# A change to a kernel

A Trainium2 kernel in Tile for eight cores. Each change is traced through the code before it is run; then its result is given, and at the end why.

## The inputs

From the reference program:

~~~python
kernel_name = 'mk_conv_seq_d1_conv_nchw512_372756'
_drawn_inputs = setup_float32
def setup_float32(seed: int = 0):
    np.random.seed(seed)
    _w = jnp.asarray
    def _rec_inputs():
        import jax
        import jax.numpy as jnp
        _gk = jax.random.key(0)
        x = 7.22e-05 + 1 * jax.random.normal(jax.random.fold_in(_gk, 1), (16, 512, 32, 32), jnp.float32)
        return x
    x = _rec_inputs()
    def _L0_conv_setup():
        import jax, jax.numpy as jnp
        import numpy as np
        NUM_GROUPS = 32
        EPS = 1e-06
        NUM_HEADS = 8
        def group_norm32(x, gamma, beta):
            b, c, h, w = x.shape
            xf = x.astype(jnp.float32).reshape(b, NUM_GROUPS, -1)
            mean = xf.mean(axis=-1, keepdims=True)
            var = xf.var(axis=-1, keepdims=True)
            xn = ((xf - mean) * jax.lax.rsqrt(var + EPS)).reshape(b, c, h, w)
            xn = xn * gamma[None, :, None, None] + beta[None, :, None, None]
            return xn.astype(x.dtype)
        key = jax.random.key(0)
        ks = jax.random.split(key, 4)
        b, c, h, w = (16, 512, 32, 32)
        x = jax.random.normal(ks[0], (b, c, h, w), dtype=jnp.float32)
        w_qkv = jax.random.normal(ks[1], (3 * c, c), dtype=jnp.float32) * (1.0 / np.sqrt(c))
        b_qkv = jnp.zeros((3 * c,), dtype=jnp.float32)
        w_proj = jax.random.normal(ks[2], (c, c), dtype=jnp.float32) * (1.0 / np.sqrt(c))
        b_proj = jnp.zeros((c,), dtype=jnp.float32)
        gamma = jnp.ones((c,), dtype=jnp.float32)
        beta = jnp.zeros((c,), dtype=jnp.float32)
        return {'x': x, 'w_qkv': w_qkv, 'b_qkv': b_qkv, 'w_proj': w_proj, 'b_proj': b_proj, 'gamma': gamma, 'beta': beta}
    _L0_conv_all = _L0_conv_setup()
    _L0_conv_in = {k: v for k, v in _L0_conv_all.items() if k in ('w_qkv', 'b_qkv', 'w_proj', 'b_proj', 'gamma', 'beta', )}
    del _L0_conv_all
    return {
        "x": x,
        "L0_conv_w_qkv": _L0_conv_in["w_qkv"],
        "L0_conv_b_qkv": _L0_conv_in["b_qkv"],
        "L0_conv_w_proj": _L0_conv_in["w_proj"],
        "L0_conv_b_proj": _L0_conv_in["b_proj"],
        "L0_conv_gamma": _L0_conv_in["gamma"],
        "L0_conv_beta": _L0_conv_in["beta"],
    }
def setup_float32(seed=0):
    import zlib
    import numpy as np
    out = dict(_drawn_inputs(seed))
    spreads = {'L0_conv_b_qkv': (0.0, 0.1),
     'L0_conv_b_proj': (0.0, 0.1),
     'L0_conv_gamma': (1.0, 0.2),
     'L0_conv_beta': (0.0, 0.1)}
    factors = {}
    for name, (base, spread) in spreads.items():
        noise = np.random.default_rng([zlib.crc32(name.encode()), seed]).standard_normal(out[name].shape)
        drawn = base * np.exp(spread * noise) if base else spread * noise
        out[name] = jnp.asarray(drawn.astype(out[name].dtype))
    for name, factor in factors.items():
        out[name] = (out[name] * factor).astype(out[name].dtype)
    return out
def setup_inputs():
    return {k: jnp.asarray(v).astype(jnp.bfloat16) for k, v in setup_float32(0).items()}
~~~

## The kernel

This version passes the check below.

~~~python
import concourse.bass as bass
import concourse.tile as tile
from concourse import mybir
from concourse.masks import make_identity
from concourse.libnrt import PhysicalAddress
from concourse.kernels.custom_comms.operand import get_peer_info
BF = mybir.dt.bfloat16
F32 = mybir.dt.float32
ACT = mybir.ActivationFunctionType
OP = mybir.AluOpType
ET = mybir.EngineType
L2P = {PhysicalAddress.from_phys(p).to_logical(): PhysicalAddress.from_phys(p) for p in range(128)}
NB = 2
NT = 4
HW = 1024
SCALE = 0.125
CYC = 3
RZ_LO = 1e-30
RZ_HI = 1e30
EPS = 1e-6
SLICES = {0: [(0, 512), (512, 512)], 1: [(0, 512), (512, 256), (768, 256)]}
def input_shard_spec():
    return {"x": (("core_a", "core_b", "hbm"), None, None, None)}
class Step:
    __slots__ = ("b", "si", "n0", "ns", "pair", "ms", "unit")
class Unit:
    __slots__ = ("b", "si", "n0", "ns", "pair", "steps", "idx", "ptiles")
def build_units():
    units = []
    for b in range(NB):
        combos = []
        for si, (n0, ns) in enumerate(SLICES[b]):
            for pair in range(4):
                combos.append((si, n0, ns, pair))
        for si, n0, ns, pair in combos:
            u = Unit()
            u.b, u.si, u.n0, u.ns, u.pair, u.idx = b, si, n0, ns, pair, len(units)
            u.steps = []
            u.ptiles = {}
            units.append(u)
    steps = []
    for u in units:
        per = 512 // u.ns
        for m0 in range(0, 8, per):
            s = Step()
            s.b, s.si, s.n0, s.ns, s.pair, s.unit = u.b, u.si, u.n0, u.ns, u.pair, u
            s.ms = list(range(m0, m0 + per))
            u.steps.append(len(steps))
            steps.append(s)
    return units, steps
def kernel(tc, ins, outs):
    nc = tc.nc
    out = outs[0]
    x, wqkv, bqkv = ins["x"], ins["L0_conv_w_qkv"], ins["L0_conv_b_qkv"]
    wproj, bproj = ins["L0_conv_w_proj"], ins["L0_conv_b_proj"]
    gamma, beta = ins["L0_conv_gamma"], ins["L0_conv_beta"]
    units, steps = build_units()
    pieces = [(b, si, n0, ns) for b in range(NB) for si, (n0, ns) in enumerate(SLICES[b])]
    LAST = pieces[-1][:2]
    parts = [(p[0], p[1], p[3], c0, c1) for p in pieces for c0, c1 in ([(0, 2), (2, 4)] if p[0] == 1 else [(0, 4)])]
    NEAR = [(1, 2, 3), (4, 5, 6, 7)]
    land = {}
    for b, si, ns, c0, c1 in parts:
        for g in range(2):
            land[b, si, c0, g] = nc.dram_tensor(f"land_{b}_{si}_{c0}_{g}", [len(NEAR[g]), (c1 - c0) * 128, ns], BF)
    redo = [nc.dram_tensor(f"redo_{b}", [8, 512, HW], BF) for b in range(NB)]
    from contextlib import ExitStack
    with ExitStack() as st:
        def pool(name, bufs=1, **kw):
            return st.enter_context(tc.tile_pool(name=name, bufs=bufs, **kw))
        const = pool("const")
        psS = pool("psS", 3, space=bass.MemoryType.PSUM)
        psM = pool("psM", 2, space=bass.MemoryType.PSUM)
        ppool = pool("ppool", 34)
        work = pool("work", 2)
        opool = pool("opool", 3)
        xs = [const.tile([128, NT, HW], BF, name=f"x{b}") for b in range(NB)]
        xn = [const.tile([128, NT, HW], BF, name=f"xn{b}") for b in range(NB)]
        wT = const.tile([128, NT, 1536], BF, name="wT")
        wpT = const.tile([128, NT, 512], BF, name="wpT")
        qk = [[const.tile([128, 2, HW], BF, name=f"qk{b}_{p}") for p in range(4)] for b in range(NB)]
        vv = [[const.tile([128, 8, 65], BF, name=f"v{b}_{m}") for m in range(8)] for b in range(NB)]
        ident = const.tile([128, 128], BF, name="ident")
        gmat = const.tile([128, 128], F32, name="gmat")
        par = const.tile([24, 128], BF, name="par")
        parT = const.tile([128, 24], F32, name="parT")
        bvb = const.tile([128, 512], BF, name="bvb")
        rzall = const.tile([128, 128], F32, name="rzall")
        def xsrc(b, t):
            return x[b, t * 128:(t + 1) * 128].rearrange("p h w -> p (h w)")
        for t in range(NT):
            nc.sync.dma_start(out=xs[0][:, t], in_=xsrc(0, t))
        nc.gpsimd.dma_start(out=par[0:4], in_=gamma.rearrange("(t p) -> t p", p=128))
        nc.gpsimd.dma_start(out=par[4:8], in_=beta.rearrange("(t p) -> t p", p=128))
        nc.gpsimd.dma_start(out=par[8:12], in_=bproj.rearrange("(t p) -> t p", p=128))
        nc.gpsimd.dma_start(out=par[12:24], in_=bqkv.rearrange("(t p) -> t p", p=128))
        for k in range(NT):
            nc.sync.dma_start(out=wT[:, k, 0:1024], in_=wqkv[0:1024, k * 128:(k + 1) * 128], transpose=True)
        for k in range(NT):
            nc.sync.dma_start(out=wT[:, k, 1024:1536], in_=wqkv[1024:1536, k * 128:(k + 1) * 128], transpose=True)
        for k in range(NT):
            nc.sync.dma_start(out=wpT[:, k, :], in_=wproj[:, k * 128:(k + 1) * 128], transpose=True)
        nc.sync.dma_start(out=bvb[:], in_=bqkv[1024:1536].rearrange("(a n) -> a n", a=1).to_broadcast([128, 512]))
        nc.sync.dma_start(out=xs[1][:], in_=x[1].rearrange("(t p) h w -> p t (h w)", p=128))
        st.enter_context(tc.manual_schedule(engines={ET.PE, ET.DVE, ET.Activation, ET.Pool}))
        make_identity(nc, ident[:])
        nc.gpsimd.memset(gmat[:], 1.0 / 16)
        nc.gpsimd.affine_select(out=gmat[:].rearrange("p (g j) -> p g j", j=16), in_=gmat[:].rearrange("p (g j) -> p g j", j=16),
                                pattern=[[-16, 8], [0, 16]], compare_op=OP.is_ge, fill=0.0, base=0, channel_multiplier=1)
        nc.gpsimd.affine_select(out=gmat[:].rearrange("p (g j) -> p g j", j=16), in_=gmat[:].rearrange("p (g j) -> p g j", j=16),
                                pattern=[[16, 8], [0, 16]], compare_op=OP.is_ge, fill=0.0, base=15, channel_multiplier=-1)
        for b in range(NB):
            for m in range(8):
                nc.gpsimd.memset(vv[b][m][:, :, 64:65], 1.0)
        def mm_tile(shape, dtype, name):
            return psM.tile(shape, dtype, name=name, tag="mm")
        wm = const.tile([128, 512], BF, name="wm")
        nc.vector.memset(wm[:], 0.0)
        epst = const.tile([128, 1], F32, name="epst")
        nc.vector.memset(epst[:], EPS)
        sq = const.tile([128, 1], F32, name="sq")
        nc.scalar.activation(sq[:], epst[:], ACT.Sqrt)
        def warm(n):
            wps = mm_tile([128, 512], F32, "wps")
            for i in range(n):
                nc.tensor.matmul(wps[:], wm[:, 0:128], wm[:], start=True, stop=True)
        warm(24)
        ptp = mm_tile([128, 24], BF, "ptp")
        nc.tensor.transpose(ptp[:], par[:], ident[0:24, 0:24])
        gT, bT, bpT, bqT = parT[:, 0:4], parT[:, 4:8], parT[:, 8:12], parT[:, 12:24]
        st2s = [const.tile([128, NT + 1, 2], F32, name=f"st2_{b}") for b in range(NB)]
        abt = [const.tile([128, 2, NT], F32, name=f"ab{b}") for b in range(NB)]
        def stat_tiles(b, halves):
            bss = {}
            for t, hs in halves:
                bss[t] = work.tile([128, 2, 6], F32, name=f"bs{t}")
                for h in hs:
                    nc.vector.bn_stats(bss[t][:, h], xs[b][:, t, h * 512:(h + 1) * 512])
            for t, hs in halves:
                nc.vector.bn_aggr(st2s[b][:, t], bss[t][:, 0:len(hs)].rearrange("p a f -> p (a f)"))
            for t, hs in halves:
                mt = st2s[b][:, t, 0:1]
                nc.vector.scalar_tensor_tensor(st2s[b][:, t, 1:2], mt, mt, st2s[b][:, t, 1:2], op0=OP.mult, op1=OP.add)
                if len(hs) == 1:
                    nc.vector.tensor_scalar(st2s[b][:, t], st2s[b][:, t], 0.5, None, op0=OP.mult)
        def stat_act(b, t, col, lo):
            junk = work.tile([128, HW], BF, name="junk")
            src = xs[b][:, t, lo:HW]
            nc.scalar.activation(junk[:, lo:HW], src, ACT.Identity, scale=1.0 / HW, accum_out=st2s[b][:, col, 0:1])
            nc.scalar.activation(junk[:, lo:HW], src, ACT.Square, scale=1.0 / 32, accum_out=st2s[b][:, col, 1:2])
        def stat_fin(b):
            st2 = st2s[b]
            gp = mm_tile([128, NT, 2], F32, "gp")
            nc.tensor.matmul(gp[:].rearrange("p t k -> p (t k)"), gmat[:], st2[:, 0:NT].rearrange("p t k -> p (t k)"), start=True, stop=(b == 1))
            if b == 0:
                nc.tensor.matmul(gp[:, NT - 1], gmat[:], st2[:, NT], start=False, stop=True)
            gs = work.tile([128, NT, 2], F32, name="gs")
            nc.vector.tensor_copy(gs[:], gp[:])
            var = work.tile([128, NT], F32, name="var")
            nc.vector.tensor_tensor(var[:], gs[:, :, 0], gs[:, :, 0], op=OP.mult)
            nc.vector.tensor_tensor(var[:], gs[:, :, 1], var[:], op=OP.subtract)
            rstd = work.tile([128, NT], F32, name="rstd")
            if b == 0:
                nc.vector.tensor_scalar(var[:], var[:], 0.0, None, op0=OP.max)
                nc.scalar.activation(rstd[:], var[:], ACT.Sqrt, bias=epst[:])
                nc.vector.reciprocal(rstd[:], rstd[:])
            else:
                nc.vector.tensor_scalar(var[:], var[:], 0.0, EPS, op0=OP.max, op1=OP.add)
                ri = rstd[:].bitcast(mybir.dt.int32)
                nc.vector.tensor_scalar(ri, var[:].bitcast(mybir.dt.int32), 1, None, op0=OP.logical_shift_right)
                nc.vector.tensor_scalar(ri, ri, -1, 0x5F3759DF, op0=OP.mult, op1=OP.add)
                tmp = work.tile([128, NT], F32, name="tmp")
                for _ in range(3):
                    nc.gpsimd.tensor_tensor(tmp[:], rstd[:], rstd[:], op=OP.mult)
                    nc.gpsimd.tensor_tensor(tmp[:], tmp[:], var[:], op=OP.mult)
                    nc.gpsimd.tensor_scalar(tmp[:], tmp[:], -0.5, 1.5, op0=OP.mult, op1=OP.add)
                    nc.gpsimd.tensor_tensor(rstd[:], rstd[:], tmp[:], op=OP.mult)
            a, bb = abt[b][:, 0], abt[b][:, 1]
            eng = nc.vector if b == 0 else nc.gpsimd
            eng.tensor_tensor(a, rstd[:], gT, op=OP.mult)
            eng.tensor_tensor(bb, gs[:, :, 0], a, op=OP.mult)
            eng.tensor_tensor(bb, bT, bb, op=OP.subtract)
        def xnorm(b, t):
            a, bb = abt[b][:, 0], abt[b][:, 1]
            if b == 0 and t == 1:
                nc.scalar.activation(xn[b][:, t], xs[b][:, t], ACT.Identity, bias=bb[:, t:t + 1], scale=a[:, t:t + 1])
            elif b == 0:
                nc.vector.tensor_scalar(xn[b][:, t], xs[b][:, t], a[:, t:t + 1], bb[:, t:t + 1], op0=OP.mult, op1=OP.add)
            else:
                nc.gpsimd.tensor_scalar(xn[b][:, t], xs[b][:, t], a[:, t:t + 1], bb[:, t:t + 1], op0=OP.mult, op1=OP.add)
        stat_act(0, 1, 1, 0)
        stat_act(0, 3, 4, 512)
        stat_tiles(0, [(0, (0, 1)), (2, (0, 1)), (3, (0,))])
        nc.vector.tensor_copy(parT[:], ptp[:])
        stat_fin(0)
        warm(9)
        for t in (0, 2, 3, 1):
            xnorm(0, t)
        KORD = (0, 2, 3, 1)
        def f_qk(b, pair, which, half):
            def go():
                ps = mm_tile([128, 512], F32, "qkps")
                ot = which * 4 + pair
                for k in KORD:
                    nc.tensor.matmul(ps[:], wT[:, k, ot * 128:(ot + 1) * 128], xn[b][:, k, half * 512:(half + 1) * 512],
                                     start=(k == KORD[0]), stop=(k == KORD[-1]))
                nc.vector.tensor_scalar(qk[b][pair][:, which, half * 512:(half + 1) * 512], ps[:], bqT[:, ot:ot + 1], None, op0=OP.add)
            return go
        def f_v(b, m):
            def go():
                ps = mm_tile([128, 512], F32, "vps")
                for k in range(NT):
                    nc.tensor.matmul(ps[:], xn[b][:, k, m * 128:(m + 1) * 128], wT[:, k, 1024:1536],
                                     start=(k == 0), stop=(k == NT - 1))
                nc.vector.tensor_tensor(vv[b][m][:, :, 0:64], ps[:].rearrange("p (h d) -> p h d", d=64),
                                        bvb[:].rearrange("p (h d) -> p h d", d=64), op=OP.add)
            return go
        o_tiles = {}
        oT_tiles = {}
        avs = {}
        zoff = [0]
        def f_av(u, es):
            nt = u.ns // 128
            ne = len(es)
            def go():
                av = mm_tile([128, 512], F32, "av")
                for q, e in enumerate(es):
                    for j in range(nt):
                        c = (q * nt + j) * 65
                        for m in range(8):
                            pt, off = u.ptiles[m]
                            nc.tensor.matmul(av[:, c:c + 65], pt[:, e, off + j * 128: off + (j + 1) * 128],
                                             vv[u.b][m][:, u.pair * 2 + e, :], start=(m == 0), stop=(m == 7))
                z0 = zoff[0]
                zoff[0] += ne * nt
                if es[0] == 0:
                    o_tiles[u.idx] = opool.tile([128, nt, 128], BF, name="o", tag="o")
                rz = rzall[:, z0:z0 + ne * nt].rearrange("p (e n a) -> p e n a", e=ne, a=1)
                avv = av[:, 0:ne * nt * 65].rearrange("p (e n d) -> p e n d", e=ne, d=65)
                nc.vector.reciprocal(rz, avv[:, :, :, 64:65])
                ov = o_tiles[u.idx][:, :, es[0] * 64:(es[-1] + 1) * 64].rearrange("p n (e d) -> p e n d", e=ne)
                nc.vector.tensor_tensor(ov, avv[:, :, :, 0:64], rz.to_broadcast([128, ne, nt, 64]), op=OP.mult)
            return go
        def f_tr(u):
            nt = u.ns // 128
            def go():
                key = (u.b, u.si)
                if key not in oT_tiles:
                    oT_tiles[key] = opool.tile([128, 4, u.ns], BF, name=f"oT{u.ns}", tag="oT")
                tp = mm_tile([128, u.ns], BF, "trps")
                for j in range(nt):
                    nc.tensor.transpose(tp[:, j * 128:(j + 1) * 128], o_tiles[u.idx][:, j], ident[:])
                nc.vector.tensor_copy(oT_tiles[key][:, u.pair], tp[:])
            return go
        y_tiles = {}
        def f_proj(b, si, n0, ns, ct):
            def go():
                key = (b, si)
                if ct == 0:
                    y_tiles[key] = opool.tile([128, NT, ns], BF, name=f"y{ns}", tag="y")
                ps = mm_tile([128, ns], F32, "pjps")
                for k in range(NT):
                    nc.tensor.matmul(ps[:], wpT[:, k, ct * 128:(ct + 1) * 128], oT_tiles[key][:, k], start=(k == 0), stop=(k == NT - 1))
                nc.vector.scalar_tensor_tensor(y_tiles[key][:, ct], ps[:], bpT[:, ct:ct + 1], xs[b][:, ct, n0:n0 + ns], op0=OP.add, op1=OP.add)
                if ct == NT - 1:
                    send(b, si, n0, ns, 2 * b, NT)
                elif b == 1 and ct == 1:
                    send(b, si, n0, ns, 0, 2)
            return go
        part_no = {(b, si, c0): i for i, (b, si, _, c0, _) in enumerate(parts)}
        flags = const.tile([1, 8, 16], F32, name="flags")
        cc = st.enter_context(tc.collective(replica_groups=[list(range(8))], shared_outs=[l[:] for l in land.values()] + [r[:] for r in redo] + [flags[:]],
                                            sems=2 * len(parts) + 1 + NB))
        first = [True]
        outr = out.rearrange("(q b) c h w -> b q c (h w)", b=NB)
        outv = out.rearrange("(q b) (t p) h w -> b p q t (h w)", b=NB, p=128)
        def send(b, si, n0, ns, c0, c1):
            recv = [cc.sems[2 * part_no[b, si, c0] + g] for g in range(2)]
            y = y_tiles[b, si]
            ld = [land[b, si, c0, g] for g in range(2)]
            for arm in tc.SwitchCoreId(engines=[ET.Pool, ET.SP], n=128):
                r = arm.logical % 8
                base = arm.logical - r
                if r != 0:
                    pi = get_peer_info(arm.pa, L2P[base])
                    g = 0 if r in NEAR[0] else 1
                    cc.remote_dma(ld[g][NEAR[g].index(r)].rearrange("(t p) n -> p t n", p=128), y[:, c0:c1], remote_sem=recv[g], pid=pi.peer_pid,
                                  routing_id=pi.peer_routing_id, dma_engine_mask=pi.peer_dma_mask)
                else:
                    if first[0]:
                        cc.wait_entry_barrier(synchronizes=[])
                    nc.sync.dma_start(out=outv[b][:, 0, c0:c1, n0:n0 + ns], in_=y[:, c0:c1])
                    for g in range(2):
                        tot = sum(bin(get_peer_info(L2P[base + q], arm.pa).peer_dma_mask).count("1") for q in NEAR[g])
                        cc.wait_inc(recv[g], tot, acquire=[ld[g][:]])
                        nc.sync.dma_start(out=outr[b][NEAR[g][0]:NEAR[g][-1] + 1, c0 * 128:c1 * 128, n0:n0 + ns], in_=ld[g][:])
            first[0] = False
        pre = []
        def last_pre(cts):
            b, si, n0, ns = pieces[-1]
            if LAST not in y_tiles:
                y_tiles[LAST] = opool.tile([128, NT, ns], BF, name="ylast", tag="y")
            for ct in cts:
                ps2 = mm_tile([128, 2, 256], F32, "pl") if ct == 2 else psS.tile([128, 2, 512], F32, name="pl", tag="s")
                pre.append(ps2[:, 0, 0:ns])
                nc.tensor.matmul(pre[ct], ident[:], xs[b][:, ct, n0:n0 + ns], start=True, stop=False)
                for k in range(3):
                    nc.tensor.matmul(pre[ct], wpT[:, k, ct * 128:(ct + 1) * 128], oT_tiles[LAST][:, k], start=False, stop=False)
        def last_fin():
            b, si, n0, ns = pieces[-1]
            y = y_tiles[LAST]
            for ct in range(NT):
                nc.tensor.matmul(pre[ct], wpT[:, 3, ct * 128:(ct + 1) * 128], oT_tiles[LAST][:, 3], start=False, stop=True)
                if ct % 2:
                    nc.scalar.activation(y[:, ct], pre[ct], ACT.Identity, bias=bpT[:, ct:ct + 1])
                    send(b, si, n0, ns, ct - 1, ct + 1)
                else:
                    nc.vector.tensor_scalar(y[:, ct], pre[ct], bpT[:, ct:ct + 1], None, op0=OP.add)
        MM = 0.263
        fill = []
        avq = []
        other = {}
        nsteps = len(steps)
        first_unit = {}
        for u in units:
            first_unit.setdefault((u.b, u.pair), u.steps[0])
        bstart = {0: 0, 1: min(u.steps[0] for u in units if u.b == 1)}
        vdone = [0, 0]
        def add(rel, dl, cost, fn, vb=None):
            fill.append([rel, dl, len(fill), cost, fn, vb])
        B1REL = 30
        half1 = {}
        for u in units:
            if u.n0 >= 512:
                half1.setdefault((u.b, u.pair), u.steps[0])
        for b in range(NB):
            for pair in range(4):
                st0 = first_unit[b, pair]
                for half in range(2):
                    for which in (1, 0):
                        if b == 0 and pair == 0 and half == 0:
                            continue
                        dl = half1[b, pair] - 3 if (half == 1 and which == 0) else st0 + 4 * half - 3
                        add(0 if b == 0 else B1REL, dl, 4 * MM, f_qk(b, pair, which, half))
            for m in range(8):
                add(0 if b == 0 else B1REL, bstart[b] + 10 + m, 4 * MM, f_v(b, m), b)
        lastu = {}
        for u in units:
            lastu[u.b, u.si] = u
            end = u.steps[-1] + 1
            nt = u.ns // 128
            n = len(u.steps)
            for es in ([(0, 1)] if nt <= 2 else [(0,), (1,)]):
                i = 4 * len(avq) + 3
                avq.append((end, i + (n + 2 if i >= 64 else max(16, min(24, 24 - (i - 16) * 8 // 24))), u, f_av(u, es), es[-1] == 1))
        for t in range(NT):
            other.setdefault(12 + 3 * t, []).append(lambda t=t: stat_tiles(1, [(t, (0, 1))]))
        other.setdefault(24, []).append(lambda: stat_fin(1))
        for t in range(NT):
            other.setdefault(25, []).append(lambda t=t: xnorm(1, t))
        S = {}
        def emit_qk(s):
            stp = steps[s]
            t = psS.tile([128, 2, 512], F32, name="s", tag="s")
            S[s] = t
            for i, m in enumerate(stp.ms):
                for e in range(2):
                    q = qk[stp.b][stp.pair]
                    nc.tensor.matmul(t[:, e, i * stp.ns:(i + 1) * stp.ns], q[64 * e:64 * e + 64, 1, m * 128:(m + 1) * 128],
                                     q[64 * e:64 * e + 64, 0, stp.n0:stp.n0 + stp.ns], start=True, stop=True)
        def emit_exp(s):
            stp = steps[s]
            p = ppool.tile([128, 2, 512], BF, name="p", tag="p")
            nc.scalar.activation(p[:], S[s][:], ACT.Exp, scale=SCALE)
            for i, m in enumerate(stp.ms):
                stp.unit.ptiles[m] = (p, i * stp.ns)
        PAV = 1.06
        PJ0 = (66, 84)
        future = {}
        for u in units:
            e = max(a[1] for a in avq if a[2] is u)
            future["tr", u.idx] = (e + 2, u.ns // 128 * 0.066)
            if lastu[u.b, u.si] is u:
                for ct in range(4):
                    future["pj", u.b, u.si, ct] = (PJ0[u.si] + 2 * ct if u.b == 0 else e + 4 + ct * u.ns // 512, 4 * MM * u.ns / 512)
        def rate(s):
            items = [(a[1], PAV) for a in avq] + [(f[1], f[3]) for f in fill] + list(future.values())
            items.sort()
            best, w = 0.0, 0.0
            for d, c in items:
                w += c
                best = max(best, w / max(1, (min(d, nsteps) - s) // CYC + 1))
            return best
        later = []
        def emit_av(s):
            _, _, u, fn, last = avq.pop(0)
            later.append((1, fn))
            if last:
                d, c = future.pop(("tr", u.idx))
                add(s + 1, s + CYC, c, f_tr(u))
                if lastu[u.b, u.si] is u and (u.b, u.si) != LAST:
                    for ct in range(4):
                        d, c = future.pop(("pj", u.b, u.si, ct))
                        add(s + CYC + 1, d if u.b == 0 else s + 2 * CYC + ct * u.ns // 512, c, f_proj(u.b, u.si, u.n0, u.ns, ct))
        for which in (1, 0):
            f_qk(0, 0, which, 0)()
        for q in range(CYC):
            emit_qk(q)
        budget = 0.0
        for c0 in range(0, nsteps, CYC):
            cyc = range(c0, min(nsteps, c0 + CYC))
            s = cyc[-1]
            for q in cyc:
                emit_exp(q)
            budget = min(budget, 0.6) + rate(s)
            for q in cyc:
                for fn in other.pop(q, []):
                    fn()
            while True:
                cand = [f for f in fill if f[0] <= s]
                f = min(cand, key=lambda f: (f[1], f[2])) if cand else None
                a = avq[0] if avq and avq[0][0] <= c0 + 1 and vdone[avq[0][2].b] == 8 else None
                if f is not None and (f[1] <= s or (budget >= f[3] * 0.5 and not (a and a[1] <= f[1]))):
                    fill.remove(f)
                    if f[5] is not None:
                        vdone[f[5]] += 1
                    later.append((2 if f[3] < 0.4 else 0, f[4]))
                    budget -= f[3]
                elif a is not None and (a[1] <= s or budget >= PAV / 2):
                    emit_av(s)
                    budget -= PAV
                else:
                    break
            for _, fn in sorted(later, key=lambda it: it[0]):
                fn()
            later.clear()
            for q in range(s + 1, min(nsteps, s + 1 + CYC)):
                emit_qk(q)
        assert len(avq) <= 1 and all(f[3] < 0.4 for f in fill), (len(avq), fill)
        for f in sorted(fill, key=lambda f: (f[1], f[2])):
            f[4]()
        fill.clear()
        last_pre((0, 1, 2))
        while avq:
            emit_av(nsteps)
        for _, fn in later:
            fn()
        last_pre((3,))
        for f in fill:
            f[4]()
        last_fin()
        g1 = const.tile([128, 128], F32, name="g1")
        g2 = const.tile([128, 128], F32, name="g2")
        gs = const.tile([128, 1], F32, name="gsum")
        ones = const.tile([128, 1], F32, name="ones")
        mine = const.tile([1, 16], F32, name="mine")
        tot = const.tile([1, 1], F32, name="tot")
        toti = const.tile([1, 1], mybir.dt.int32, name="toti")
        nc.vector.memset(ones[:], 1.0)
        nc.vector.tensor_scalar(g1[:], rzall[:], RZ_LO, None, op0=OP.is_ge)
        nc.vector.scalar_tensor_tensor(g2[:], rzall[:], RZ_HI, g1[:], op0=OP.is_le, op1=OP.mult)
        nc.vector.tensor_reduce(gs[:], g2[:], axis=mybir.AxisListType.X, op=OP.add)
        cnt = mm_tile([1, 1], F32, "cnt")
        nc.tensor.matmul(cnt[:], gs[:], ones[:], start=True, stop=True)
        nc.vector.tensor_copy(mine[:], cnt[:].to_broadcast([1, 16]))
        fsem = cc.sems[2 * len(parts)]
        inc = cc.remote_dma_broadcast_einops(flags[:], mine[:], remote_sem=fsem, repeat="R p f -> S p R f")
        cc.wait_inc(fsem, inc, acquire=[flags[:]])
        nc.vector.tensor_reduce(tot[:], flags[:, :, 0], axis=mybir.AxisListType.X, op=OP.add)
        nc.vector.tensor_copy(toti[:], tot[:])
        good = nc.values_load(toti[0:1, 0:1], min_val=0, max_val=8 * 128 * 128)
        def slow(b):
            y = xn[b]
            with tc.For_i(0, HW, 128) as n0:
                oT = opool.tile([128, 4, 128], BF, name="oTs", tag="oT")
                for pair in range(4):
                    o = opool.tile([128, 1, 128], BF, name="os", tag="o")
                    qs = work.tile([128, 128], BF, name="qs")
                    nc.vector.tensor_copy(qs[:], qk[b][pair][:, 0, bass.ds(n0, 128)])
                    for e in range(2):
                        h = slice(64 * e, 64 * e + 64)
                        sc = psS.tile([128, 2, 512], F32, name="sc", tag="s")
                        for m in range(2):
                            nc.tensor.matmul(sc[:, m], qs[h], qk[b][pair][h, 1, m * 512:(m + 1) * 512], start=True, stop=True)
                        scf = sc[:].rearrange("p a f -> p (a f)")
                        mx = work.tile([128, 1], F32, name="mx")
                        nc.vector.tensor_reduce(mx[:], scf, axis=mybir.AxisListType.X, op=OP.max)
                        nc.vector.tensor_scalar(mx[:], mx[:], -SCALE, None, op0=OP.mult)
                        p = ppool.tile([128, 2, 512], BF, name="ps", tag="p")
                        pf = p[:].rearrange("p a f -> p (a f)")
                        nc.scalar.activation(pf, scf, ACT.Exp, scale=SCALE, bias=mx[:])
                        pt = mm_tile([128, 8, 128], BF, "pts")
                        for m in range(8):
                            nc.tensor.transpose(pt[:, m], pf[:, m * 128:(m + 1) * 128], ident[:])
                        pts = ppool.tile([128, 8, 128], BF, name="ptsb", tag="p")
                        nc.vector.tensor_copy(pts[:], pt[:])
                        av = mm_tile([128, 512], F32, "avs")
                        for m in range(8):
                            nc.tensor.matmul(av[:, 0:65], pts[:, m], vv[b][m][:, pair * 2 + e, :], start=(m == 0), stop=(m == 7))
                        rz = work.tile([128, 1], F32, name="rzs")
                        nc.vector.reciprocal(rz[:], av[:, 64:65])
                        nc.vector.tensor_scalar(o[:, 0, h], av[:, 0:64], rz[:], None, op0=OP.mult)
                    tp = mm_tile([128, 128], BF, "tps")
                    nc.tensor.transpose(tp[:], o[:, 0], ident[:])
                    nc.vector.tensor_copy(oT[:, pair], tp[:])
                for ct in range(NT):
                    ps = mm_tile([128, 128], F32, "pjs")
                    for k in range(NT):
                        nc.tensor.matmul(ps[:], wpT[:, k, ct * 128:(ct + 1) * 128], oT[:, k], start=(k == 0), stop=(k == NT - 1))
                    nc.vector.scalar_tensor_tensor(y[:, ct, bass.ds(n0, 128)], ps[:], bpT[:, ct:ct + 1], xs[b][:, ct, bass.ds(n0, 128)], op0=OP.add, op1=OP.add)
            recv = cc.sems[2 * len(parts) + 1 + b]
            for arm in tc.SwitchCoreId(engines=[ET.Pool, ET.SP], n=128):
                r = arm.logical % 8
                base = arm.logical - r
                if r != 0:
                    pi = get_peer_info(arm.pa, L2P[base])
                    cc.remote_dma(redo[b][r].rearrange("(t p) n -> p t n", p=128), y[:], remote_sem=recv, pid=pi.peer_pid,
                                  routing_id=pi.peer_routing_id, dma_engine_mask=pi.peer_dma_mask)
                else:
                    tot_r = sum(bin(get_peer_info(L2P[base + q], arm.pa).peer_dma_mask).count("1") for q in range(1, 8))
                    nc.sync.dma_start(out=outv[b][:, 0], in_=y[:])
                    cc.wait_inc(recv, tot_r, acquire=[redo[b][:]])
                    nc.sync.dma_start(out=outr[b][1:8], in_=redo[b][1:8])
        with tc.If(good != 8 * 128 * 128, preferred_fallthrough_block=False):
            for b in range(NB):
                slow(b)
~~~

## The check

Each version is built for the chip and then run in the instruction-level simulator with its race detector on. The run must end, and the outputs must be finite and agree with the reference within bounds. A version can fail by a data race, a semaphore race, a deadlock, NaN or inf, wrong values, a read of memory that it has not written, or a refusal by the build. The simulator fills memory that was never written with NaN and refuses most reads of bytes that still belong to an earlier tile. Tile gives a tile its slot at its first write; tiles of one tag take their slots in the order in which the code first writes them, while other ready work may be reordered; a deadlock over slots is found when the kernel is built.

## Change 1, to the kernel above

~~~diff
--- before.py
+++ after.py
@@ -71,7 +71,7 @@
         const = pool("const")
         psS = pool("psS", 3, space=bass.MemoryType.PSUM)
         psM = pool("psM", 2, space=bass.MemoryType.PSUM)
-        ppool = pool("ppool", 34)
+        ppool = pool("ppool", 23)
         work = pool("work", 2)
         opool = pool("opool", 3)
         xs = [const.tile([128, NT, HW], BF, name=f"x{b}") for b in range(NB)]
~~~

### Trace

1. The diff has one hunk: `ppool = pool("ppool", 34)` becomes `ppool = pool("ppool", 23)`. It touches SBUF tag "p", which holds `p` in `emit_exp` and, in the rare path, `ps` and `ptsb`. Each tile is BF, 2 KiB per partition. No shape, semaphore, PSUM bank or index changes, and space only shrinks.

2. Who frees a "p" slot? `emit_exp(s)` writes one tile per step, and `f_av` reads it as `pt[:, e, ...]` with e = 0 or 1. For `b == 0`, nt = 4, so `es` is `(0,)` then `(1,)`: two queue entries per unit of 8 steps. Tiles 0..7 are free only after entry 1 (call it AV1) has run. Exp 23 is the 24th tile, so with 23 slots it needs AV1.

3. Where may AV1 stand? Cycle `c0=21` writes exps 21, 22, 23, then the filler, then `emit_qk` 24, 25, 26. AV1 in that filler precedes those matmuls in PE order and is harmless. AV1 in cycle 24 or later stands behind `emit_qk(26)`. `psS` has 3 slots, so S tile 26 takes the slot of S tile 23, read by exp 23. The budget must therefore be run by hand.

4. Costs: projection or V filler c = 1.052, taken at budget 0.526 or when due. An AV costs 1.06, taken at 0.53 or when due. Filler deadlines: 1, 5, 5, 9, 10, 11, 12, 13×3, 14, 15, 16, 17, 17, 21, 21, 25, 29, 37, and so on. AV0 has i = 3, deadline 27; AV1 has i = 7, deadline 31.

5. First cycles, the maximum of `rate` lying at deadline 16:
 - s=2: 13c/5 = 2.735; takes 1, 5, 5; left −0.421.
 - s=5: 10c/4 = 2.63; takes 9, 10; left 0.105.
 - s=8: 8c/3 = 2.805; takes 11, 12, 13; left −0.246.
 - s=11: 5c/2 = 2.63; takes 13, 13; left 0.280.
 - s=14: 3c/1 = 3.156; takes 14, 15, 16; left 0.280.

 No AV goes out, since `vdone[0]` is 7.

6. For s=17 the near deadlines give only 4c/2 = 2.104, so the far ones need a sum. Up to deadline 91 remain 37 items of c (38.924), 20 AVs (21.2) and 10 transposes (2.64): 62.764. The divisor is (91−17)//3+1 = 25, giving 2.511. Deadline 85 gives 2.488 and 93 gives 2.495, so 2.511 rules. Budget is 2.791; it takes 17, 17, 21, leaving −0.365. `vdone[0]` becomes 8, but AV0 at 27 loses to filler 21.

7. s=20: 59.608/24 = 2.484, budget 2.119. It takes 21, then 25 (25 is before AV0's 27), leaving 0.015. AV0 needs 0.53 and is not taken.

8. s=23, the cycle of exp 23: 57.504/23 = 2.500, budget 2.515. Filler 29 yields to AV0 at 27 (`a[1] <= f[1]`), so AV0 goes: 1.455. Filler 29 is before AV1's 31: 0.403. Next filler is 37, not due, and 0.403 < 0.526. AV1 is not due (31 > 23), and 0.403 < 0.53. The loop breaks without AV1, and `emit_qk` 24, 25, 26 follow.

9. s=26: about 2.9 of budget, and AV1 is taken first, thus after `emit_qk(26)` on PE. The ring is: exp 23 waits for a "p" slot from AV1; AV1 stands behind `emit_qk(26)` in the PE order held by `manual_schedule`; `emit_qk(26)` waits for the `psS` slot that exp 23 must read. The slack of the forecast is 0.13 of budget.

10. Does the steady state also break? Later b = 0 entries settle at i + 16, so unit k ends by 8k + 23, in the cycle of exp 8k + 23 itself; that closes with 23 slots. Units of b = 1 use i + n + 2, which is earlier. The rare path holds few "p" tiles at once. Only the start, where deadlines are i + 24, fails.

11. The slot ring at exp 23 is independent of timing, since both engine orders are fixed by the code. No wrong byte is read before it. The forecast is a deadlock over slots, found at the build.

Verdict before the run: it deadlocks (chance of passing: 5 in 100).

### Result

The version deadlocked.

~~~text
concourse.bass_interp.DeadlockException: Deadlock detected!
Tile p_540 (needed by I-541, InstActivation from kernel.py::374) is waiting for a slot of tag 'p' (without tag= or offset=, a tile's tag is its name) of pool 'ppool' (bufs=23); all of that tag's slots are held by p_308, p_310, p_312, p_341, p_343, p_345, p_368, p_370, p_372, p_401, p_403, p_405, p_428, p_430, p_432, p_466, p_468, p_470, p_504, p_506, p_508, p_536, p_538.
Tile s_595 (needed by I-596, InstMatmult from kernel.py::369) is waiting for a slot of tag 's' (without tag= or offset=, a tile's tag is its name) of pool 'psS' (bufs=3); all of that tag's slots are held by s_533, s_589, s_592.
If the tiles on a line above must be live at the same time, raise bufs= for their tag or give some of them another tag.
Core 0, ins I-597, InstMatmult from kernel.py::369 deadlocked waiting for instruction I-596, InstMatmult from kernel.py::369 to start in instruction I-597
Core 0, ins I-599, InstActivation from kernel.py::374 deadlocked waiting for instruction I-541, InstActivation from kernel.py::374 to start in instruction I-599
Core 0, ins I-601, InstActivation from kernel.py::374 deadlocked waiting for instruction I-599, InstActivation from kernel.py::374 to start in instruction I-601
Core 0, ins I-603, InstActivation from kernel.py::374 deadlocked waiting for instruction I-597, InstMatmult from kernel.py::369 to complete in instruction I-603
Core 0, ins I-603, InstActivation from kernel.py::374 deadlocked waiting for instruction I-596, InstMatmult from kernel.py::369 to complete in instruction I-603
Core 0, ins I-605, InstMatmult from kernel.py::154 deadlocked waiting for instruction I-597, InstMatmult from kernel.py::369 to start in instruction I-605
Core 0, ins I-607, InstTensorCopy from kernel.py::158 deadlocked waiting for instruction I-605, InstMatmult from kernel.py::154 to complete in instruction I-607
[cut]
~~~

## Trying a fix

Steps 8 and 9 hold: p_540 is exp 23's tile with all 23 slots held, and s_595 is step 26's score tile behind s_533, s_589 and s_592. The repair must make each b = 0 unit's last AV due by 8k+23; the ramp above 16 breaks that.

~~~diff
--- before.py
+++ after.py
@@ -353,5 +353,5 @@
             for es in ([(0, 1)] if nt <= 2 else [(0,), (1,)]):
                 i = 4 * len(avq) + 3
-                avq.append((end, i + (n + 2 if i >= 64 else max(16, min(24, 24 - (i - 16) * 8 // 24))), u, f_av(u, es), es[-1] == 1))
+                avq.append((end, i + (n + 2 if i >= 64 else 16), u, f_av(u, es), es[-1] == 1))
         for t in range(NT):
             other.setdefault(12 + 3 * t, []).append(lambda t=t: stat_tiles(1, [(t, (0, 1))]))
~~~

Every b = 0 unit's second AV is now due at 8k+23, so it is emitted no later than the cycle of the exp that needs its slot, before the next emit_qk. By hand AV0 moves to s=17, after the last V filler, and AV1 to s=20. Order among fillers shifts, so the three "o" slots and the closing assert carry some risk; transposes stay due one cycle later and the deadlines from i = 64 are unchanged. Chance of passing: 91 in 100.

The patched version passed the check.

The run confirms that 23 slots build and pass with the b = 0 entries at i + 16; the patched version was not run on a chip. It cures the fault for the check and keeps the smaller pool, but gives up postponing those entries by up to 8 steps. In the cause, "must make" is too strong: an entry picked early by budget serves as well. The moves to s=17 and s=20 remain hand counts.

## Why change 1 failed

The deciding rule comes from the code's order: the last reader of a "p" tile has to be written before the score matmul that waits for the PSUM slot of the exp taking over that tile's slot. With 34 slots, tile 0 was first needed at exp 34, in cycle `c0=33`. Deadline 31 lets unit 0's second entry go out no later than the cycle before, so no ring could form there.

On a chip. The build stops while the instructions are being ordered, so no program exists and nothing reaches a chip.

The trace in hindsight. Steps 8 and 9 decided it: 0.403 against 0.53, then exp 23 behind the late AV1. Recounted, the rates and picks of steps 5 to 8 hold. Step 9 rested on PE order being held by `manual_schedule`; the message bears it out.

Step 10 is argued incompletely: "Only the start, where deadlines are i + 24, fails" passes over the middle entries. i = 23 and 31 have deadlines 45 and 50, while the cycles of exps 39 and 47, which need those slots, end at s=41 and s=47. Deadlines alone therefore do not settle those units; an early pick by budget would have to. i = 39, with deadline 56, is due in the cycle of exp 55, which ends at s=56. The patched version puts the three at 39, 47 and 55, so each is due in its cycle whatever the budget. How the old deadlines would have fared there was not run, since the build stopped at exp 23.

To carry over. When a pool that the exps fill is shrunk in a kernel with fixed engine order, find for each old tile the exp that takes over its slot, not only for the first one, and check that the last reader of the old tile is written before the score matmul that waits for that exp's own PSUM slot.
